# A change to a kernel

A Trainium2 kernel in Tile for eight cores. Each change is traced through the code before it is run; then its result is given, and at the end why.

## The reference

~~~python
import numpy as np
import jax
import jax.numpy as jnp
def _softmax(x, axis=-1):
    return jax.nn.softmax(x, axis=axis)
def _gelu(x):
    return jax.nn.gelu(x, approximate=True)
def _silu(x):
    return jax.nn.silu(x)
def _sigmoid(x):
    return jax.nn.sigmoid(x)
def _layernorm(x, axis=-1, eps=1e-05):
    m = jnp.mean(x, axis=axis, keepdims=True)
    v = jnp.var(x, axis=axis, keepdims=True)
    return (x - m) / jnp.sqrt(v + eps)
def _scatter_add(tgt, idx, src, axis=0):
    return tgt.at[idx].add(src)
def _segment_sum(src, seg, n):
    return jax.ops.segment_sum(src, seg, n)
kernel_name = 'mk_seq_postln_d1_jaxref_r8_d1ba2f'
def setup_float32(seed: int=0):
    np.random.seed(seed)
    _w = jnp.asarray
    def _L0_attn_setup():
        import jax, jax.numpy as jnp
        import numpy as np
        HIDDEN = 512
        NUM_HEADS = 32
        HEAD_DIM = HIDDEN // NUM_HEADS
        def _fp8_roundtrip(x):
            return x.astype(jnp.float8_e4m3fn).astype(jnp.float32)
        key = jax.random.key(0)
        ks = jax.random.split(key, 10)
        B, S = (2, 512)
        hidden_states = jax.random.normal(ks[0], (B, S, HIDDEN), dtype=jnp.float32)
        scale = 0.02
        def lin(kw, kb):
            w = jax.random.normal(kw, (HIDDEN, HIDDEN), dtype=jnp.float32) * scale
            b = jax.random.normal(kb, (HIDDEN,), dtype=jnp.float32) * scale
            return (w, b)
        wq, bq = lin(ks[1], ks[2])
        wk, bk = lin(ks[3], ks[4])
        wv, bv = lin(ks[5], ks[6])
        wl, bl = lin(ks[7], ks[8])
        wq, bq = (_fp8_roundtrip(wq), _fp8_roundtrip(bq))
        wk, bk = (_fp8_roundtrip(wk), _fp8_roundtrip(bk))
        wv, bv = (_fp8_roundtrip(wv), _fp8_roundtrip(bv))
        return {'hidden_states': hidden_states, 'wq': wq, 'bq': bq, 'wk': wk, 'bk': bk, 'wv': wv, 'bv': bv, 'wl': wl, 'bl': bl}
    _L0_attn_in = _L0_attn_setup()
    def _L0_ffn_setup():
        import jax, jax.numpy as jnp
        import numpy as np
        import math
        B, S, IN, OUT = (4, 256, 512, 512)
        E, R, K = (8, 64, 128)
        SCALE = 64.0 / 64.0
        MULTIPLIER = 1.0
        key = jax.random.key(0)
        ks = jax.random.split(key, 6)
        return {'x': jax.random.normal(ks[0], (B, S, IN), jnp.float32), 'W_org': jax.random.normal(ks[1], (OUT, IN), jnp.float32) * 0.02, 'lora_down': jax.random.normal(ks[2], (E, IN, R), jnp.float32) * 0.02, 'lora_up': jax.random.normal(ks[3], (E, R, OUT), jnp.float32) * 0.02, 'lora_keys': jax.random.normal(ks[4], (E, K), jnp.float32), 'Wq': jax.random.normal(ks[5], (K, IN), jnp.float32) * 0.02}
    _L0_ffn_in = _L0_ffn_setup()
    _d = {'L0_attn_hidden_states': _L0_attn_in['hidden_states'], 'L0_attn_wq': _L0_attn_in['wq'], 'L0_attn_bq': _L0_attn_in['bq'], 'L0_attn_wk': _L0_attn_in['wk'], 'L0_attn_bk': _L0_attn_in['bk'], 'L0_attn_wv': _L0_attn_in['wv'], 'L0_attn_bv': _L0_attn_in['bv'], 'L0_attn_wl': _L0_attn_in['wl'], 'L0_attn_bl': _L0_attn_in['bl'], 'L0_ffn_W_org': _L0_ffn_in['W_org'], 'L0_ffn_lora_down': _L0_ffn_in['lora_down'], 'L0_ffn_lora_up': _L0_ffn_in['lora_up'], 'L0_ffn_lora_keys': _L0_ffn_in['lora_keys'], 'L0_ffn_Wq': _L0_ffn_in['Wq']}
    _x0 = _d['L0_attn_hidden_states']
    _d['L0_attn_hidden_states'] = jax.random.normal(jax.random.fold_in(jax.random.key(0), 1), (4, 256, 512), dtype=_x0.dtype)
    del _x0
    return _d
def reference_float32(L0_attn_hidden_states, L0_attn_wq, L0_attn_bq, L0_attn_wk, L0_attn_bk, L0_attn_wv, L0_attn_bv, L0_attn_wl, L0_attn_bl, L0_ffn_W_org, L0_ffn_lora_down, L0_ffn_lora_up, L0_ffn_lora_keys, L0_ffn_Wq):
    def _L0_attn_ref(hidden_states, wq, bq, wk, bk, wv, bv, wl, bl):
        import jax, jax.numpy as jnp
        import numpy as np
        HIDDEN = 512
        NUM_HEADS = 32
        HEAD_DIM = HIDDEN // NUM_HEADS
        def _fp8_roundtrip(x):
            return x.astype(jnp.float8_e4m3fn).astype(jnp.float32)
        B, S, E = hidden_states.shape
        H, D = (NUM_HEADS, HEAD_DIM)
        q = (hidden_states @ wq.T + bq).reshape(B, S, H, D)
        k = (hidden_states @ wk.T + bk).reshape(B, S, H, D)
        v = (hidden_states @ wv.T + bv).reshape(B, S, H, D)
        latent = hidden_states @ wl.T + bl
        scores = jnp.einsum('bshd,bstd->bsht', q, k) / np.sqrt(D).astype(np.float32)
        probs = jax.nn.softmax(scores, axis=-1)
        context = jnp.einsum('bsht,bstd->bshd', probs, v).reshape(B, S, E)
        return context
    def _L0_ffn_ref(x, W_org, lora_down, lora_up, lora_keys, Wq):
        import jax, jax.numpy as jnp
        import numpy as np
        import math
        B, S, IN, OUT = (4, 256, 512, 512)
        E, R, K = (8, 64, 128)
        SCALE = 64.0 / 64.0
        MULTIPLIER = 1.0
        base = jnp.einsum('bsi,oi->bso', x, W_org)
        q = jnp.einsum('bi,ki->bk', x.mean(axis=1), Wq)
        scores = jnp.einsum('bk,ek->be', q, lora_keys) / math.sqrt(K)
        coeffs = jax.nn.softmax(scores, axis=-1)
        h = jnp.einsum('bsi,eir->bser', x, lora_down)
        delta = jnp.einsum('be,bser,ero->bso', coeffs, h, lora_up)
        return base + delta * (SCALE * MULTIPLIER)
    x = L0_attn_hidden_states
    x = _layernorm(x + _L0_attn_ref(x, L0_attn_wq, L0_attn_bq, L0_attn_wk, L0_attn_bk, L0_attn_wv, L0_attn_bv, L0_attn_wl, L0_attn_bl), axis=-1)
    x = _layernorm(x + _L0_ffn_ref(x, L0_ffn_W_org, L0_ffn_lora_down, L0_ffn_lora_up, L0_ffn_lora_keys, L0_ffn_Wq), axis=-1)
    return x
_drawn_inputs = setup_float32
def setup_float32(seed=0):
    import zlib
    import numpy as np
    out = dict(_drawn_inputs(seed))
    spreads = {}
    factors = {'L0_attn_wq': 3.133,
     'L0_attn_bq': 8.0,
     'L0_attn_wk': 2.825,
     'L0_attn_bk': 8.0,
     'L0_attn_bv': 8.0,
     'L0_ffn_lora_keys': 8.0,
     'L0_ffn_Wq': 8.0}
    for name, (base, spread) in spreads.items():
        noise = np.random.default_rng([zlib.crc32(name.encode()), seed]).standard_normal(out[name].shape)
        drawn = base * np.exp(spread * noise) if base else spread * noise
        out[name] = jnp.asarray(drawn.astype(out[name].dtype))
    for name, factor in factors.items():
        out[name] = (out[name] * factor).astype(out[name].dtype)
    return out
def setup_inputs():
    return {k: jnp.asarray(v).astype(jnp.bfloat16) for k, v in setup_float32(0).items()}
def reference(**inputs):
    out = reference_float32(**{k: v.astype(jnp.float32) for k, v in inputs.items()})
    return jax.tree.map(lambda v: v.astype(jnp.bfloat16), out)
~~~

## The kernel

This version passes the check below.

~~~python
from contextlib import ExitStack
from itertools import product
import concourse.bass as bass
import concourse.tile as tile
from concourse import mybir
from concourse.libnrt import get_dma_mask_from_physical, logical_to_physical_core_id
from concourse.masks import make_identity
BF = mybir.dt.bfloat16
F32 = mybir.dt.float32
ACT = mybir.ActivationFunctionType
ALU = mybir.AluOpType
AX = mybir.AxisListType
ET = mybir.EngineType
MESH = ("core_a", "core_b")
EPS = 1e-5
def input_shard_spec():
    return {"L0_attn_hidden_states": (MESH, "hbm", None)}
def _route(arm, rank):
    node = arm.logical - arm.logical % 8 + rank
    phys = logical_to_physical_core_id(node)
    return phys % 8, arm.pa.rid, get_dma_mask_from_physical(arm.pa.phys, phys)
def kernel(tc: tile.TileContext, ins: dict, outs: list) -> None:
    nc = tc.nc
    x_d = ins["L0_attn_hidden_states"][:].flatten_outer_dims()
    w_d = ins["L0_attn_wq"][:].rearrange("(p c) i -> p c i", c=4)
    wo_d = ins["L0_ffn_W_org"][:]
    down_d = ins["L0_ffn_lora_down"][:]
    up_d = ins["L0_ffn_lora_up"][:]
    keys_d = ins["L0_ffn_lora_keys"][:]
    fq_d = ins["L0_ffn_Wq"][:]
    out_d = outs[0][:].flatten_outer_dims()
    with tc.sbuf_pool(name="sb", bufs=1) as sb, tc.psum_pool(name="ps", bufs=1) as psp:
        keep = [psp.tile([128, 512], F32, name="bank%d" % b) for b in range(4)]
        early = tc.psum_pool(name="early", bufs=1)
        pool = early.__enter__()
        bank = [pool.tile([128, 512], F32, name="early%d" % b)[:] for b in range(4)]
        bank += [b[:] for b in keep]
        half = [b.bitcast(BF) for b in bank]
        recv = sb.tile([128, 8], F32, name="recv")
        gath = [sb.tile([128, 512], BF, name="gath%d" % r) for r in range(8)]
        mine = sb.tile([128, 512], BF, name="mine")
        coll = tc.collective(
            replica_groups=[list(range(8))],
            shared_outs=[recv[:]] + [g[:] for g in gath[1:]],
            sems=8,
        )
        order = tc.manual_schedule(engines={ET.PE, ET.Activation, ET.DVE, ET.SP, ET.Pool})
        with order, ExitStack() as stack:
            x = sb.tile([128, 512], BF, name="x")
            w0 = sb.tile([128, 4, 512], BF, name="w0")
            wt = {j: sb.tile([128, 4, 512], BF, name="wt%d" % j) for j in (1, 2)}
            wz = sb.tile([128, 512], BF, name="wz")
            nc.vector.memset(wz[:], 0.0)
            bias = [sb.tile([128, 512], BF, name="bias%d" % j) for j in range(3)]
            for j in range(3):
                nc.vector.memset(bias[j][:], 0.0)
            center = sb.tile([128, 128], BF, name="center")
            nc.vector.memset(center[:], -1.0 / 512.0)
            ident = sb.tile([128, 128], BF, name="ident")
            make_identity(nc, ident[:])
            nc.sync.dma_start(out=x[:], in_=x_d)
            for c in (slice(0, 1), slice(1, 2), slice(2, 4)):
                nc.sync.dma_start(out=w0[:, c], in_=w_d[:, c])
            nc.scalar.preload_act_table_set("natural_log_exp_and_others")
            for j, c in enumerate("qkv"):
                nc.gpsimd.dma_start(out=bias[j][0:1, :], in_=ins["L0_attn_b" + c][:].unsqueeze(0))
            fq = sb.tile([128, 512], BF, name="fq")
            keys = sb.tile([8, 128], BF, name="keys")
            wo = sb.tile([128, 4, 512], BF, name="wo")
            down = sb.tile([128, 8, 4, 64], BF, name="down")
            up = sb.tile([128, 4, 512], BF, name="up")
            for j, c in ((1, "k"), (2, "v")):
                nc.sync.dma_start_transpose(out=wt[j][:], in_=ins["L0_attn_w" + c][:])
            for c in range(4):
                nc.sync.dma_start(out=wo[:, c], in_=wo_d[c * 128 : c * 128 + 128])
            nc.sync.dma_start(out=fq[:], in_=fq_d)
            nc.sync.dma_start(out=keys[:], in_=keys_d)
            for e in (slice(0, 4), slice(4, 8)):
                nc.sync.dma_start(
                    out=down[:, e].rearrange("p e c r -> p e (c r)"),
                    in_=down_d[e].rearrange("e (p c) r -> p e (c r)", c=4),
                )
            for c in (slice(0, 2), slice(2, 4)):
                nc.sync.dma_start(
                    out=up[:, c],
                    in_=up_d.rearrange("e r o -> (e r) o").rearrange("(c p) o -> p c o", p=128)[:, c],
                )
            eps = sb.tile([128, 1], F32, name="eps")
            nc.vector.memset(eps[:], EPS)
            V = sb.tile([128, 32, 17], BF, name="V")
            nc.vector.memset(V[:, :, 16:17], 1.0)
            pmask = sb.tile([128, 2], F32, name="pmask")
            nc.vector.tensor_reduce(
                out=pmask[:],
                in_=ident[:].rearrange("p (a par d) -> p par a d", par=2, d=16),
                axis=AX.XY,
                op=ALU.add,
            )
            def vcopy(out, in_):
                nc.vector.tensor_copy(out=out, in_=in_)
            def acopy(out, in_):
                nc.scalar.copy(out=out, in_=in_)
            def busy(b, n, cols=512):
                for _ in range(n):
                    nc.tensor.matmul(
                        bank[b][:, 0:cols], lhsT=wz[:, 0:128], rhs=wz[:, 0:cols],
                        start=True, stop=True,
                    )
            PS = {(0, 0): 4, (0, 1): 5, (1, 0): 6, (1, 1): 7, (2, 0): 0, (2, 1): 1}
            TB = {(0, 0): 0, (0, 1): 2, (1, 0): 0, (1, 1): 2, (2, 0): 0, (2, 1): 2}
            ps = {
                key: bank[b][:, 0:256].rearrange("p (c n) -> p c n", c=2) for key, b in PS.items()
            }
            def bias_mm(j, hf, start):
                nc.tensor.matmul(
                    ps[j, hf],
                    lhsT=ident[:, 0:1].to_broadcast([128, 128]),
                    rhs=bias[j][:].rearrange("p (q c) -> p c q", c=4)[:, hf * 2 : hf * 2 + 2],
                    start=start,
                    stop=not start,
                )
            busy(7, 32, 64)
            xT = sb.tile([128, 4, 128], BF, name="xT")
            xTj = sb.tile([128, 4, 128], BF, name="xTj")
            hx = [half[b][:, 0:512].rearrange("p (c n) -> p c n", c=4) for b in range(8)]
            for ic in range(4):
                nc.tensor.transpose(
                    hx[4 + ic // 2][:, ic % 2, :], x[:, ic * 128 : (ic + 1) * 128], ident[:]
                )
            vcopy(xT[:, 0:2], hx[4][:, 0:2])
            acopy(xT[:, 2:4], hx[5][:, 0:2])
            for ic in range(4):
                nc.gpsimd.tensor_copy(
                    out=xTj[:, ic].rearrange("p (j tb r) -> p j tb r", j=4, tb=4),
                    in_=xT[:, ic].rearrange("p (tb j r) -> p j tb r", tb=4, j=4),
                )
            wT = {}
            def trans_w(j, hf):
                for g in range(8):
                        k, ic = (g // 4, g % 4) if hf == 0 else (g % 2, g // 2)
                        hb = half[TB[j, hf] + ic // 2].rearrange("p (i k m) -> p i k m", i=4, k=2)
                        nc.tensor.transpose(
                            hb[:, ic % 2, k, :],
                            w0[:, hf * 2 + k, ic * 128 : (ic + 1) * 128],
                            ident[:],
                        )
                wT[j, hf] = sb.tile([128, 4, 2, 128], BF, name="wT%d%d" % (j, hf))
            def evac_w(j, hf, part, eng=None):
                b = TB[j, hf] + part
                (eng or (vcopy, acopy)[part])(
                    wT[j, hf][:, part * 2 : part * 2 + 2].rearrange("p i k m -> p (i k m)"),
                    half[b][:, 0:512],
                )
            hd = [sb.tile([128, 32, 16], BF, name="hd%d" % j) for j in range(2)]
            def proj_mm(j, hf, first=False, last=True, ics=range(4)):
                for ic in ics:
                    nc.tensor.matmul(
                        ps[j, hf],
                        lhsT=(xTj if j == 2 else xT)[:, ic, :],
                        rhs=wT[j, hf][:, ic] if j == 0 else wt[j][:, ic].rearrange(
                            "p (q c) -> p c q", c=4
                        )[:, hf * 2 : hf * 2 + 2],
                        start=first and ic == 0,
                        stop=last and ic == 3,
                    )
            def proj_hd(j, hf):
                if j < 2:
                    out = hd[j][:, :, hf * 8 : hf * 8 + 8].rearrange("p t (c q) -> p c q t", c=2)
                else:
                    out = V[:, :, 0:16].rearrange("p t (q c) -> p c q t", c=4)
                    out = out[:, hf * 2 : hf * 2 + 2]
                high = half[PS[j, hf]][:, 1:512:2]
                nc.vector.transpose(
                    out=out, in_=high.rearrange("p (c h q) -> p c q h", c=2, q=4)
                )
            def dT(j, jj, b, k):
                nc.tensor.transpose(
                    hx[b][:, k, :],
                    hd[j][:, jj * 8 : jj * 8 + 8, :].rearrange("p t d -> p (t d)"),
                    ident[:],
                )
            trans_w(0, 0)
            evac_w(0, 0, 0)
            evac_w(0, 0, 1)
            busy(7, 1, 256)
            busy(7, 1, 64)
            trans_w(0, 1)
            evac_w(0, 1, 0, acopy)
            evac_w(0, 1, 1, vcopy)
            proj_mm(0, 0, first=True, last=False)
            bias_mm(0, 0, False)
            proj_hd(0, 0)
            proj_mm(0, 1, first=True, last=False)
            bias_mm(0, 1, False)
            proj_hd(0, 1)
            bias_mm(1, 0, True)
            proj_mm(1, 0)
            proj_hd(1, 0)
            bias_mm(1, 1, True)
            proj_mm(1, 1)
            proj_hd(1, 1)
            qs = sb.tile([128, 4, 4, 2, 32], BF, name="qs")
            hq = [hx[4 + g][:, 0:2].rearrange("p j (tb h) -> p j tb h", tb=4) for g in range(2)]
            for jj in range(4):
                dT(0, jj, 4 + jj // 2, jj % 2)
            for e in range(2):
                nc.vector.tensor_scalar(
                    out=qs[:, 0:2, :, e], in0=hq[0], scalar1=pmask[:, e : e + 1], scalar2=None,
                    op0=ALU.mult,
                )
                nc.scalar.activation(
                    qs[:, 2:4, :, e], hq[1], ACT.Copy, scale=pmask[:, e : e + 1]
                )
            ks = sb.tile([128, 4, 128], BF, name="ks")
            bias_mm(2, 0, True)
            for jj in range(4):
                dT(1, jj, 6 + jj // 2, jj % 2)
            vcopy(ks[:, 0:2], hx[6][:, 0:2])
            acopy(ks[:, 2:4], hx[7][:, 0:2])
            proj_mm(2, 0)
            proj_hd(2, 0)
            S = [bank[4 + rg] for rg in range(4)]
            for rg2, j, tb, rg1 in product(range(2), range(4), range(4), range(2)):
                rg = rg2 * 2 + rg1
                p, c = tb % 2 * 64, tb // 2 * 128 + j * 32
                nc.tensor.matmul(
                    S[rg][p : p + 64, c : c + 32],
                    lhsT=qs[rg * 32 : rg * 32 + 32, j, tb],
                    rhs=ks[rg * 32 : rg * 32 + 32, j, tb * 32 : tb * 32 + 32],
                    start=j == 0 and tb < 2,
                    stop=False,
                    skip_group_check=True,
                )
            nm = sb.tile([128, 4, 8], BF, name="nm")
            P = [sb.tile([128, 2, 128], BF, name="P%d" % rg) for rg in range(4)]
            PT = sb.tile([128, 4, 2, 128], BF, name="PT")
            def neg_max(rg):
                nc.vector.tensor_reduce(
                    out=nm[:, rg, :],
                    in_=S[rg][:, 0:256].rearrange("p (s t) -> p s t", t=32),
                    axis=AX.X,
                    op=ALU.max,
                    negate=True,
                )
            def sub_max(rg, act=True):
                nc.tensor.matmul(
                    S[rg][:, 0:256],
                    lhsT=ident[:],
                    rhs=nm[:, rg, :].unsqueeze(2).to_broadcast([128, 8, 32]),
                    start=False,
                    stop=True,
                    skip_group_check=True,
                )
                if act:
                    exp_p(rg)
            def exp_p(rg):
                nc.scalar.activation(
                    P[rg][:].rearrange("p b m -> p (b m)"), S[rg][:, 0:256], ACT.Exp, scale=0.25
                )
            def trans_p(rg):
                for e in range(2):
                    nc.tensor.transpose(hx[4 + rg][:, e, :], P[rg][:, e, :], ident[:])
            def context(rg):
                for e in range(2):
                    for tb in range(4):
                        for j in range(4):
                            a = rg * 2 + e
                            nc.tensor.matmul(
                                O[tb * 32 : tb * 32 + 32, j, a * 64 : a * 64 + 17],
                                lhsT=PT[j * 32 : j * 32 + 32, rg, tb // 2].rearrange(
                                    "p (g h) -> p g h", g=4
                                )[:, tb % 2 * 2 + e],
                                rhs=V[j * 32 : j * 32 + 32, tb * 8 + a, :],
                                start=True,
                                stop=True,
                            )
            bias_mm(2, 1, True)
            proj_mm(2, 1, ics=range(2))
            for rg in range(4):
                neg_max(rg)
                sub_max(rg)
                if rg < 2:
                    proj_mm(2, 1, ics=(rg + 2,))
            trans_p(0)
            trans_p(1)
            proj_hd(2, 1)
            early.__exit__(None, None, None)
            mid = tc.psum_pool(name="mid", bufs=1)
            O = mid.__enter__().tile([128, 4, 512], F32, name="O")
            vcopy(PT[:, 0], hx[4][:, 0:2])
            trans_p(2)
            vcopy(PT[:, 1], hx[5][:, 0:2])
            acopy(PT[:, 2], hx[6][:, 0:2])
            trans_p(3)
            vcopy(PT[:, 3], hx[7][:, 0:2])
            for rg in range(4):
                context(rg)
            cc = stack.enter_context(coll)
            sem_x, sem_g = cc.sems[0], cc.sems
            kps = bank[4][:, 256:272]
            for k in range(4):
                nc.tensor.matmul(
                    kps[:, k * 4 : k * 4 + 4],
                    lhsT=keys[:],
                    rhs=ident[0:8, (k // 2 + k) % 2 : 8 : 2],
                    start=True,
                    stop=True,
                )
            keysT = sb.tile([128, 2, 2, 4], BF, name="keysT")
            nc.scalar.activation(
                keysT[:].rearrange("p k m c -> p (k m c)"), kps, ACT.Copy,
                scale=128.0**-0.5 / 256.0,
            )
            xv = x[:].rearrange("p (h d) -> p h d", d=16)
            dh = [slice(0, 8), slice(8, 16)]
            Y = [keep[2 + hf][:, 0:256].rearrange("p (h d) -> p h d", d=8) for hf in range(2)]
            def trans_wo(c, b):
                for oc in range(4):
                    nc.tensor.transpose(hx[b][:, oc, :], wo[:, oc, c::4], ident[:])
            def evac_wo(c, b):
                acopy(woT[:, c], half[b][:, 0:512])
            for hf in range(2):
                nc.tensor.matmul(
                    Y[hf], lhsT=ident[:], rhs=xv[:, :, dh[hf]], start=True, stop=False
                )
            gps = keep[1][:, 320:384].rearrange("p (c e) -> p c e", c=4)
            gT = sb.tile([128, 4, 16], BF, name="gT")
            for c in range(4):
                nc.tensor.matmul(
                    gps[:, c, :],
                    lhsT=fq[:, c::4],
                    rhs=keysT[:].rearrange("p k m c -> p (k m c)"),
                    start=True,
                    stop=True,
                )
            acopy(gT[:], gps)
            woT = sb.tile([128, 4, 512], BF, name="woT")
            for c in range(2):
                trans_wo(c, 4 + c)
                evac_wo(c, 4 + c)
            high = O[:].rearrange("p j (a d) -> p (j a) d", d=64).bitcast(BF)[:, :, 1:34:2]
            raw = sb.tile([128, 17, 32], BF, name="raw")
            rinv = sb.tile([128, 32], BF, name="rinv")
            for ds in (slice(16, 17), slice(0, 8), slice(8, 16)):
                nc.vector.transpose(out=raw[:, ds], in_=high[:, :, ds].rearrange("p a d -> p d a"))
                if ds.start == 0:
                    with nc.allow_low_precision(reason="the context is rounded to bfloat16"):
                        nc.vector.reciprocal(rinv[:], raw[:, 16])
            mid.__exit__(None, None, None)
            ctx = sb.tile([128, 32, 16], BF, name="ctx")
            late = tc.psum_pool(name="late", bufs=1)
            pool = late.__enter__()
            bank = [pool.tile([128, 512], F32, name="late%d" % b)[:] for b in range(4)]
            bank += [b[:] for b in keep]
            half = [b.bitcast(BF) for b in bank]
            hx = [h[:, 0:512].rearrange("p (c n) -> p c n", c=4) for h in half]
            gcp = bank[1][:, 320:384].rearrange("p (c e) -> p c e", c=4)
            gc = sb.tile([128, 4, 16], BF, name="gc")
            st = sb.tile([128, 2, 6], F32, name="sta")
            YT = [bank[2 + q][:, 0:256].rearrange("p (c n) -> p c n", c=2) for q in range(2)]
            for c in range(4):
                nc.tensor.matmul(
                    YT[c // 2][:, c % 2], lhsT=x[:, c::4], rhs=ident[:], start=c % 2 == 0, stop=False,
                    skip_group_check=True,
                )
            for hf in range(2):
                ds = dh[hf]
                nc.vector.tensor_tensor(
                    out=ctx[:, :, ds].rearrange("p h d -> p d h"),
                    in0=raw[:, ds],
                    in1=rinv[:].unsqueeze(1).to_broadcast([128, 8, 32]),
                    op=ALU.mult,
                )
                nc.tensor.matmul(
                    Y[hf], lhsT=ident[:], rhs=ctx[:, :, ds], start=False, stop=True
                )
                if hf == 0:
                    nc.tensor.matmul(gcp, lhsT=ident[:], rhs=gT[:], start=True, stop=False)
                    for c in range(4):
                        nc.tensor.matmul(
                            gcp,
                            lhsT=center[:],
                            rhs=gT[:, c : c + 1, :].to_broadcast([128, 4, 16]),
                            start=False,
                            stop=c == 3,
                        )
                    acopy(gc[:], gcp)
            for c in range(4):
                nc.tensor.matmul(
                    YT[c // 2][:, c % 2], lhsT=ctx[:].rearrange("p h d -> p (h d)")[:, c::4], rhs=ident[:],
                    start=False, stop=True, skip_group_check=True,
                )
            yT = sb.tile([128, 4, 128], BF, name="yT")
            for q in range(2):
                acopy(yT[:, q * 2 : q * 2 + 2], YT[q])
            trans_wo(2, 0)
            trans_wo(3, 1)
            for hf in range(2):
                nc.vector.bn_stats(out=st[:, hf, :], in_=keep[2 + hf][:, 0:256])
            mv = sb.tile([128, 2], F32, name="mva")
            nc.vector.bn_aggr(out=mv[:], in_=st[:])
            lv = sb.tile([128, 2], F32, name="lv")
            r = sb.tile([128, 1], BF, name="r")
            negm = sb.tile([128, 1], BF, name="negm")
            nc.scalar.activation(lv[:, 0:1], mv[:, 1:2], ACT.Ln, bias=eps[:])
            nc.scalar.activation(r[:], lv[:, 0:1], ACT.Exp, scale=-0.5)
            nc.vector.tensor_scalar(
                out=negm[:], in0=mv[:, 0:1], scalar1=-1.0, scalar2=None, op0=ALU.mult
            )
            yg = bank[0][:, 256:272]
            ygs = sb.tile([128, 16], BF, name="ygs")
            sc = bank[1][:, 256:272]
            part = sb.tile([128, 8], F32, name="part")
            def center_y(q):
                nc.tensor.matmul(
                    YT[q],
                    lhsT=negm[:].to_broadcast([128, 128]),
                    rhs=ident[:].unsqueeze(1).to_broadcast([128, 2, 128]),
                    start=False,
                    stop=True,
                    skip_group_check=True,
                )
            center_y(0)
            for c in range(4):
                nc.tensor.matmul(yg, lhsT=yT[:, c], rhs=gc[:, c], start=c == 0, stop=c == 3)
            center_y(1)
            vcopy(ygs[:], yg)
            ycT = sb.tile([128, 4, 128], BF, name="ycT")
            for q in range(2):
                acopy(ycT[:, q * 2 : q * 2 + 2], YT[q])
            nc.tensor.matmul(
                sc, lhsT=r[:].to_broadcast([128, 128]), rhs=ygs[:], start=True, stop=True
            )
            vcopy(part[0:64, :], sc[0:64, 0:8])
            vcopy(part[64:128, :], sc[64:128, 8:16])
            eps2 = sb.tile([128, 1], F32, name="eps2")
            nc.vector.tensor_scalar(
                out=eps2[:], in0=mv[:, 1:2], scalar1=EPS, scalar2=EPS, op0=ALU.add, op1=ALU.mult
            )
            for c in (2, 3):
                for q in range(2):
                    cols = slice(q * 256, q * 256 + 256)
                    vcopy(woT[:, c, cols], half[c - 2][:, cols])
            n_x = None
            for arm in tc.SwitchCoreId([ET.Pool], n=128):
                pid, rid, mask = _route(arm, (arm.logical % 8) ^ 1)
                mask &= -mask
                n_x = bin(mask).count("1")
                cc.remote_dma(
                    recv[:], part[:], remote_sem=sem_x, pid=pid, routing_id=rid, dma_engine_mask=mask
                )
            cc.wait_inc(sem_x, n_x, acquire=[recv[:]])
            tot = sb.tile([128, 8], F32, name="tot")
            gm = sb.tile([128, 1], F32, name="gm")
            nc.vector.tensor_tensor_reduce(
                out=tot[:], in0=part[:], in1=recv[:], scale=-1.0, scalar=3.0e38,
                op0=ALU.add, op1=ALU.min, accum_out=gm[:],
            )
            ge = sb.tile([128, 8], F32, name="ge")
            gs = sb.tile([128, 1], F32, name="gs")
            h = sb.tile([128, 512], BF, name="h")
            for hf, b in enumerate((2, 3)):
                for ic in range(4):
                    nc.tensor.matmul(
                        bank[b][:, 0:256].rearrange("p (e r) -> p e r", e=4),
                        lhsT=ycT[:, ic, :],
                        rhs=down[:, hf * 4 : hf * 4 + 4, ic, :],
                        start=ic == 0,
                        stop=ic == 3,
                    )
                if hf:
                    nc.scalar.activation(
                        ge[:], tot[:], ACT.Exp, bias=gm[:], scale=-1.0, accum_out=gs[:]
                    )
                (acopy, vcopy)[hf](h[:, hf * 256 : hf * 256 + 256], bank[b][:, 0:256])
            hb = [hx[b][:, 0, :] for b in (4, 5, 0, 1)]
            def base_mm(ic, hf):
                nc.tensor.matmul(
                    Y[hf],
                    lhsT=ycT[:, ic, :],
                    rhs=woT[:, ic].rearrange("p (h d) -> p h d", d=16)[:, :, dh[hf]],
                    start=False,
                    stop=False,
                    skip_group_check=True,
                )
            def trans_h(c):
                nc.tensor.transpose(hb[c], h[:, c * 128 : c * 128 + 128], ident[:])
            base_mm(0, 0)
            trans_h(0)
            trans_h(1)
            base_mm(0, 1)
            base_mm(1, 0)
            base_mm(1, 1)
            trans_h(2)
            trans_h(3)
            base_mm(2, 0)
            base_mm(3, 0)
            base_mm(2, 1)
            base_mm(3, 1)
            cf = sb.tile([128, 4], F32, name="cf")
            nc.vector.reciprocal(gs[:], gs[:])
            nc.scalar.activation(cf[:], ge[:, 0:4], ACT.Copy, scale=gs[:])
            hT = [sb.tile([128, 128], BF, name="hT%d" % c) for c in range(4)]
            for c in (0, 2):
                nc.vector.tensor_scalar(
                    out=hT[c][:],
                    in0=hb[c],
                    scalar1=ge[:, c : c + 1],
                    scalar2=gs[:],
                    op0=ALU.mult,
                    op1=ALU.mult,
                )
                nc.scalar.activation(
                    hT[c + 1][:], hb[c + 1], ACT.Copy, scale=cf[:, c + 1 : c + 2]
                )
            st2 = sb.tile([128, 2, 6], F32, name="stb")
            def up_mm(c, hf):
                nc.tensor.matmul(
                    Y[hf],
                    lhsT=hT[c][:],
                    rhs=up[:, c].rearrange("p (h d) -> p h d", d=16)[:, :, dh[hf]],
                    start=False,
                    stop=c == 3,
                    skip_group_check=True,
                )
            for c, hf in ((0, 0), (0, 1), (1, 0), (2, 0), (3, 0), (1, 1), (2, 1), (3, 1)):
                up_mm(c, hf)
            ubf = sb.tile([128, 32, 16], BF, name="ubf")
            for hf in range(2):
                nc.vector.bn_stats(out=st2[:, hf, :], in_=keep[2 + hf][:, 0:256])
            acopy(ubf[:, :, dh[0]], Y[0])
            mv2 = sb.tile([128, 2], F32, name="mvb")
            nc.vector.bn_aggr(out=mv2[:], in_=st2[:])
            r2 = sb.tile([128, 1], F32, name="r2")
            vcopy(ubf[:, :, dh[1]], Y[1])
            nc.scalar.activation(lv[:, 1:2], mv2[:, 1:2], ACT.Ln, bias=eps2[:])
            nc.scalar.activation(r2[:], lv[:, 1:2], ACT.Exp, scale=-0.5)
            nc.vector.tensor_scalar(
                out=mine[:],
                in0=ubf[:].rearrange("p h d -> p (h d)"),
                scalar1=mv2[:, 0:1],
                scalar2=r2[:],
                op0=ALU.subtract,
                op1=ALU.mult,
            )
            for arm in tc.SwitchCoreId([ET.Pool, ET.SP, ET.Activation], n=128):
                rk = arm.logical % 8
                if rk:
                    if rk % 2 == 0:
                        nc.gpsimd.tensor_copy(out=mine[0:1, 0:1], in_=mine[0:1, 0:1])
                    pid, rid, mask = _route(arm, 0)
                    cc.remote_dma(
                        gath[rk][:], mine[:], remote_sem=sem_g[rk], pid=pid, routing_id=rid,
                        dma_engine_mask=mask,
                    )
                else:
                    nc.sync.dma_start(out=out_d[0:128, :], in_=mine[:])
                    for k, s in enumerate((1, 3, 5, 4, 7, 2, 6)):
                        src = logical_to_physical_core_id(arm.logical + s)
                        n = bin(get_dma_mask_from_physical(src, arm.pa.phys)).count("1")
                        cc.wait_inc(sem_g[s], n, acquire=[gath[s][:]])
                        q = nc.scalar if k in (1, 3) else nc.sync
                        q.dma_start(out=out_d[s * 128 : (s + 1) * 128, :], in_=gath[s][:])
            late.__exit__(None, None, None)
~~~

## The check

Each version is built for the chip and then run in the instruction-level simulator with its race detector on. The run must end, and the outputs must be finite and agree with the reference within bounds. A version can fail by a data race, a semaphore race, a deadlock, NaN or inf, wrong values, a read of memory that it has not written, or a refusal by the build. The simulator fills memory that was never written with NaN and refuses most reads of bytes that still belong to an earlier tile. Tile gives a tile its slot at its first write; tiles of one tag take their slots in the order in which the code first writes them, while other ready work may be reordered; a deadlock over slots is found when the kernel is built.

## Change 1, to the kernel above

~~~diff
--- before.py
+++ after.py
@@ -335,9 +335,8 @@
                 )
             acopy(gT[:], gps)
             woT = sb.tile([128, 4, 512], BF, name="woT")
-            for c in range(2):
-                trans_wo(c, 4 + c)
-                evac_wo(c, 4 + c)
+            trans_wo(0, 4)
+            evac_wo(0, 4)
             high = O[:].rearrange("p j (a d) -> p (j a) d", d=64).bitcast(BF)[:, :, 1:34:2]
             raw = sb.tile([128, 17, 32], BF, name="raw")
             rinv = sb.tile([128, 32], BF, name="rinv")
@@ -375,6 +374,17 @@
                     Y[hf], lhsT=ident[:], rhs=ctx[:, :, ds], start=False, stop=True
                 )
                 if hf == 0:
+                    trans_wo(1, 5)
+                else:
+                    for c in range(4):
+                        nc.tensor.matmul(
+                            YT[c // 2][:, c % 2],
+                            lhsT=ctx[:].rearrange("p h d -> p (h d)")[:, c::4],
+                            rhs=ident[:],
+                            start=False,
+                            stop=True,
+                            skip_group_check=True,
+                        )
                     nc.tensor.matmul(gcp, lhsT=ident[:], rhs=gT[:], start=True, stop=False)
                     for c in range(4):
                         nc.tensor.matmul(
@@ -384,15 +394,11 @@
                             start=False,
                             stop=c == 3,
                         )
-                    acopy(gc[:], gcp)
-            for c in range(4):
-                nc.tensor.matmul(
-                    YT[c // 2][:, c % 2], lhsT=ctx[:].rearrange("p h d -> p (h d)")[:, c::4], rhs=ident[:],
-                    start=False, stop=True, skip_group_check=True,
-                )
             yT = sb.tile([128, 4, 128], BF, name="yT")
             for q in range(2):
                 acopy(yT[:, q * 2 : q * 2 + 2], YT[q])
+                if q == 0:
+                    acopy(gc[:], gcp)
             trans_wo(2, 0)
             trans_wo(3, 1)
             for hf in range(2):
@@ -424,10 +430,11 @@
             for c in range(4):
                 nc.tensor.matmul(yg, lhsT=yT[:, c], rhs=gc[:, c], start=c == 0, stop=c == 3)
             center_y(1)
+            ycT = sb.tile([128, 4, 128], BF, name="ycT")
+            vcopy(ycT[:, 0:2], YT[0])
             vcopy(ygs[:], yg)
-            ycT = sb.tile([128, 4, 128], BF, name="ycT")
-            for q in range(2):
-                acopy(ycT[:, q * 2 : q * 2 + 2], YT[q])
+            acopy(ycT[:, 2:4], YT[1])
+            evac_wo(1, 5)
             nc.tensor.matmul(
                 sc, lhsT=r[:].to_broadcast([128, 128]), rhs=ygs[:], start=True, stop=True
             )
@@ -438,9 +445,7 @@
                 out=eps2[:], in0=mv[:, 1:2], scalar1=EPS, scalar2=EPS, op0=ALU.add, op1=ALU.mult
             )
             for c in (2, 3):
-                for q in range(2):
-                    cols = slice(q * 256, q * 256 + 256)
-                    vcopy(woT[:, c, cols], half[c - 2][:, cols])
+                vcopy(woT[:, c], half[c - 2][:, 0:512])
             n_x = None
             for arm in tc.SwitchCoreId([ET.Pool], n=128):
                 pid, rid, mask = _route(arm, (arm.logical % 8) ^ 1)
@@ -468,11 +473,8 @@
                         start=ic == 0,
                         stop=ic == 3,
                     )
-                if hf:
-                    nc.scalar.activation(
-                        ge[:], tot[:], ACT.Exp, bias=gm[:], scale=-1.0, accum_out=gs[:]
-                    )
-                (acopy, vcopy)[hf](h[:, hf * 256 : hf * 256 + 256], bank[b][:, 0:256])
+                acopy(h[:, hf * 256 : hf * 256 + 256], bank[b][:, 0:256])
+            nc.scalar.activation(ge[:], tot[:], ACT.Exp, bias=gm[:], scale=-1.0, accum_out=gs[:])
             hb = [hx[b][:, 0, :] for b in (4, 5, 0, 1)]
             def base_mm(ic, hf):
                 nc.tensor.matmul(
~~~

### Trace

1. Hunks in order.
   - H1: the two-trip loop becomes `trans_wo(0, 4)` / `evac_wo(0, 4)`. It touches keep[0] and `woT[:, 0]`.
   - H2: in the `hf` loop, trip 0 gets `trans_wo(1, 5)` (keep[1], bf16 columns 0:512). Trip 1 gets the four ctx matmuls into YT (late banks 2, 3) and the gcp group (late bank 1, columns 320:384).
   - H3: the old YT loop and the old `acopy(gc[:], gcp)` go. The gc copy now sits between the two yT copies.
   - H4: `ycT[:, 0:2]` is copied by DVE ahead of `ygs`, `ycT[:, 2:4]` by ACT, then `evac_wo(1, 5)`.
   - H5: each of `woT[:, 2]` and `woT[:, 3]` is copied in one 512-column vcopy.
   - H6: both halves of h are copied by ACT, and the Exp giving ge and gs follows them.

2. H1, H2: does every part of `woT` still get written? `woT[:, 0]` comes from `evac_wo(0, 4)`, `woT[:, 1]` from `evac_wo(1, 5)` in H4, and 2 and 3 from H5. The first reader is `base_mm(0, 0)`, after the h block; `base_mm(1, 0)` reads part 1 later still. All four writers precede these in the code, so the tracked dependencies hold the reads back.

3. H2: do `trans_wo(1, 5)` and its evacuation name the same bytes? The closures look up `hx` and `half` at call time. Both calls come after the late rebinding `bank += [b[:] for b in keep]`, so index 5 is keep[1] in both. The transposes write `hx[5][:, oc, :]` for oc 0, 1, 2, 3, which are bf16 columns 0:128 through 384:512. The evacuation reads `half[5][:, 0:512]`, the same 1024 bytes.

4. Does anything overwrite keep[1] in the longer interval? Earlier, gps occupied f32 columns 320:384, and `acopy(gT[:], gps)` stands before `trans_wo(1, 5)`. A bf16 transpose clears the bank's written-bits, but the gps data is already copied, and its columns lie beyond 0:256 in any case. Between transposes and evacuation, PE writes Y[1] (keep[3]), YT (late 2, 3), gcp and sc (late 1), and yg (late 0). None is keep[1]. The next writer is `trans_h(1)` through `hb` index 1, `hx[5]`, after the evacuation in code order. That pair is a write after a read on one tile and is ordered.

5. The `else` branch: how often does it run, and with what? For hf = 0, DVE writes `ctx[:, :, 0:8]`, PE adds to Y[0], then transposes wo. For hf = 1, DVE writes `ctx[:, :, 8:16]`, PE adds to Y[1], then for c = 0..3 the lhsT `[:, c::4]` reads all of ctx. Both halves are written by then. YT keeps the sums started with x: c = 0 and 2 had `start=True`, one per bank, and c = 1 and 3 found clear bits. Nothing between touches late banks 2 or 3, so all four ctx matmuls add to set bits.

6. The gcp group: one ident matmul with `start=True`, then four center matmuls with `stop` at c = 3, all consecutive on PE in late bank 1. No other live data is in that bank, since sc and `trans_wo(3, 1)` come later. `gT` was written before. The group runs exactly once, so its value is unchanged.

7. The gc copy: could `trans_wo(3, 1)` collide with it or destroy gcp? PE's transposes write bank 1, f32 columns 0:256, while ACT may be reading 320:384. The bytes are disjoint but the bank is one, and the Trainium skill's PSUM page makes any two engines in one bank and quadrant at once an error. Both go through the same late tile, where same-bank accesses of two engines are serialized even when the columns differ. In code order `acopy(gc[:], gcp)` comes first, so PE waits for it. The first reader of gc, the yg loop, is later still.

8. Can these waits form a cycle? ACT runs yT q0, gc, yT q1, Ln, Exp, ycT q1, evac. PE runs Y[1], YT, gcp, `trans_wo(2, 0)`, `trans_wo(3, 1)`, center_y(0), yg, center_y(1), sc. Each wait points to an earlier line: gc on gcp, `trans_wo(3, 1)` on gc, center_y on yT and negm, sc on `ygs` and r. Every engine follows code order, so no cycle arises. The late tiles keep their first-write order: banks 2, 3, 1, 0.

9. H4: `vcopy(ycT[:, 0:2], YT[0])` has shapes [128, 2, 128] on both sides, one fp32 PSUM input and a bf16 SBUF output, which is legal for DVE. It follows center_y(0), so it takes the centered values. The uncentered copy in yT was read out before center_y(0) wrote, in code order. DVE reads late bank 2 while PE may write bank 3 in center_y(1); the banks differ. `vcopy(ygs[:], yg)` reads bank 0 after the c = 3 matmul. `ycT` is now allocated before its first write by either engine, and its two writers cover 0:2 and 2:4.

10. H5: does yg or sc harm the wo transposes in banks 0 and 1? yg's `start=True` clears bits, not data, and writes 256:272 only; sc is the same in bank 1. The vcopies read f32 columns 0:256, so wo parts 2 and 3 are intact. Shapes [128, 512] match on both sides, and the DVE reads narrow dtypes from PSUM legally.

11. H6: does the h block lose a wait? For b = 2 and 3, the h matmuls overwrite YT after reading ycT, whose copies are exactly the last reads of those banks. Both acopies follow their bank's group, and `trans_h` waits for h. The Exp reads `tot` and `gm`, written by the earlier DVE reduction after `cc.wait_inc(sem_x, n_x, acquire=[recv[:]])`. The readers `nc.vector.reciprocal(gs[:], gs[:])`, `cf` and the hT scalings all stand after it. On DVE nothing between the reduction and the reciprocal is needed by ACT, so the late Exp cannot block.

12. Exchange: `part` still comes from sc's two 64-row copies, and `remote_dma`, the wait counts and the final gather are untouched. Moving local copies alters only timing before the send; no semaphore of the exchange gains or loses an increment.

13. Weighing: no hunk leaves a byte unwritten, a group broken or a pair of accesses unordered. The riskiest new access is ACT's read of gcp beside PE's transposes in late bank 1, closed by `acopy(gc[:], gcp)` preceding `trans_wo(3, 1)` on one tracked tile. Next is the long stay of wo part 1 in keep[1], closed by `evac_wo(1, 5)` ahead of `trans_h(1)`. The forecast is that the version passes.

Verdict before the run: it passes the check (chance of passing: 92 in 100).

### Result

The version passed the check.

## Why change 1 passed

A near version gave wrong values:

~~~text
AssertionError: relative error 1.193602e-01 > 2e-2
assert 0.11936015276895691 < 0.02
~~~

From that version to this one (the hunks that bear on the fault; 4 others are left out):

~~~diff
--- before.py
+++ after.py
@@ -348,5 +347,4 @@
                         nc.vector.reciprocal(rinv[:], raw[:, 16])
             mid.__exit__(None, None, None)
-            ctd = sb.tile([128, 16, 32], BF, name="ctd")
             ctx = sb.tile([128, 32, 16], BF, name="ctx")
             late = tc.psum_pool(name="late", bufs=1)
@@ -368,5 +366,5 @@
                 ds = dh[hf]
                 nc.vector.tensor_tensor(
-                    out=ctd[:, ds],
+                    out=ctx[:, :, ds].rearrange("p h d -> p d h"),
                     in0=raw[:, ds],
                     in1=rinv[:].unsqueeze(1).to_broadcast([128, 8, 32]),
@@ -374,7 +372,18 @@
                 )
                 nc.tensor.matmul(
-                    Y[hf], lhsT=ident[:], rhs=ctd[:, ds].rearrange("p d h -> p h d"), start=False, stop=True
+                    Y[hf], lhsT=ident[:], rhs=ctx[:, :, ds], start=False, stop=True
                 )
                 if hf == 0:
+                    trans_wo(1, 5)
+                else:
+                    for c in range(4):
+                        nc.tensor.matmul(
+                            YT[c // 2][:, c % 2],
+                            lhsT=ctx[:].rearrange("p h d -> p (h d)")[:, c::4],
+                            rhs=ident[:],
+                            start=False,
+                            stop=True,
+                            skip_group_check=True,
+                        )
                     nc.tensor.matmul(gcp, lhsT=ident[:], rhs=gT[:], start=True, stop=False)
                     for c in range(4):
@@ -386,13 +395,9 @@
                             stop=c == 3,
                         )
-                    acopy(gc[:], gcp)
-            for c in range(4):
-                nc.tensor.matmul(
-                    YT[c // 2][:, c % 2], lhsT=ctd[:, c * 4 : c * 4 + 4].rearrange("p d h -> p (d h)"), rhs=ident[:],
-                    start=False, stop=True, skip_group_check=True,
-                )
             yT = sb.tile([128, 4, 128], BF, name="yT")
             for q in range(2):
                 acopy(yT[:, q * 2 : q * 2 + 2], YT[q])
+                if q == 0:
+                    acopy(gc[:], gcp)
             trans_wo(2, 0)
             trans_wo(3, 1)
~~~

The place where the near version broke is the block of YT matmuls, which the change moves into the `else` branch, because YT is a sum of x and the context that must agree feature by feature. The x part is `lhsT=x[:, c::4]`, so chunk c holds features 4m + c, whose d within a head is congruent to c modulo 4. The moved lines keep `lhsT=ctx[:].rearrange("p h d -> p (h d)")[:, c::4]`, the same features in the same order. `fq[:, c::4]`, `wo[:, oc, c::4]` and `down` split as `(p c)` use that order too.

The near version stored the context d-major in `ctd` and took `ctd[:, c * 4 : c * 4 + 4]` flattened as `(d h)`. Its chunk 0 held d = 0 to 3, where x's chunk 0 holds d = 0, 4, 8, 12. Column 1 of that lhsT, which is partition 1 of YT, then added the context of feature h = 1, d = 0, which is feature 16, to x's feature 4. Y itself stayed right, since it was read back through `p d h -> p h d`.

The wrong sums fed yT and ycT, and so the router, the down product and the base product. That gives finite wrong values and fits relative error 1.193602e-01. The rule comes from the code: operands summed in one PSUM region must list features in one order. Apart from the `ctd` lines, the removed lines shown, such as `acopy(gc[:], gcp)` under `if hf == 0:`, are those of the kernel before the change, which passes, so they do not make the fault.

The trace in hindsight. Step 5 decided it in part: it checked that both halves of ctx are written and that YT's bits are set, but never compared the `c::4` order with x's, which is where the near version failed. Steps 3, 4, 7 and 9 close the bank and reader risks correctly. The list in step 4 is inexact: it leaves out `trans_wo(2, 0)` and `trans_wo(3, 1)`, which write late banks 0 and 1, and it names sc, which the code places after `evac_wo(1, 5)`; none of these is keep[1], so its conclusion holds.

Step 12 is false in "alters only timing before the send": the h copies and the Exp of the last hunk stand after `cc.remote_dma` and `cc.wait_inc` in code order, and step 11 itself places the Exp there. No semaphore count of the exchange changes, so the conclusion holds.

The pass settles the simulator's ordering of the gcp read, the long stay in keep[1] and the later Exp; the chip was not run.

To carry over. When a change moves or relays out one operand of matmuls that accumulate into a shared PSUM region, work out which feature each column of every summand holds, and compare that with the order in which the later weights are read.
